# Splitting the recurrent step of a two-layer residual RNN into two output halves, each with its own PSUM bank and its own semaphore counts

A Trainium2 kernel in raw Bass, reviewed for correctness before it was run.

## The reference

~~~python
import numpy as np
import jax
import jax.numpy as jnp
def _softmax(x, axis=-1):
    return jax.nn.softmax(x, axis=axis)
def _gelu(x):
    return jax.nn.gelu(x, approximate=True)
def _silu(x):
    return jax.nn.silu(x)
def _sigmoid(x):
    return jax.nn.sigmoid(x)
def _layernorm(x, axis=-1, eps=1e-05):
    m = jnp.mean(x, axis=axis, keepdims=True)
    v = jnp.var(x, axis=axis, keepdims=True)
    return (x - m) / jnp.sqrt(v + eps)
def _scatter_add(tgt, idx, src, axis=0):
    return tgt.at[idx].add(src)
def _segment_sum(src, seg, n):
    return jax.ops.segment_sum(src, seg, n)
kernel_name = 'mk_cond_resid_d2_seqx_r2_609f6d'
def setup_inputs(seed: int=0):
    np.random.seed(seed)
    _w = jnp.asarray
    def _rec_inputs():
        import jax
        import jax.numpy as jnp
        _rk = jax.random.key(seed)
        x = -0.000125 + 0.9999 * jax.random.normal(jax.random.fold_in(_rk, 1), (2, 2048, 512), jnp.float32)
        _lenS = 2048 - jax.random.randint(jax.random.fold_in(_rk, 7), (2,), 0, max(1, 2048 // 4) + 1, jnp.int32)
        _lenS2 = 2048 - jax.random.randint(jax.random.fold_in(_rk, 8), (2,), 0, max(1, 2048 // 4) + 1, jnp.int32)
        cond_1024 = -0.00493535 + 1.00056 * jax.random.normal(jax.random.fold_in(_rk, 11), (2, 512), jnp.float32)
        return (x, cond_1024)
    x, cond_1024 = _rec_inputs()
    def _L0_cond_setup():
        import jax, jax.numpy as jnp
        import numpy as np
        N, T, D, H = (64, 256, 512, 512)
        key = jax.random.key(seed)
        k1, k2, k3, k4 = jax.random.split(key, 4)
        x = jax.random.normal(k1, (N, T, D), dtype=jnp.float32)
        h0 = jax.random.normal(k2, (N, H), dtype=jnp.float32)
        Wx = jax.random.normal(k3, (D, H), dtype=jnp.float32) / np.sqrt(D)
        Wh = jax.random.normal(k4, (H, H), dtype=jnp.float32) / np.sqrt(H)
        b = jnp.zeros((H,), dtype=jnp.float32)
        return {'x': x, 'h0': h0, 'Wx': Wx, 'Wh': Wh, 'b': b}
    _L0_cond_all = _L0_cond_setup()
    _L0_cond_in = {k: v for k, v in _L0_cond_all.items() if k in ('Wx', 'Wh', 'b')}
    del _L0_cond_all
    def _L1_cond_setup():
        import jax, jax.numpy as jnp
        import numpy as np
        N, T, D, H = (64, 256, 512, 512)
        key = jax.random.key(seed)
        k1, k2, k3, k4 = jax.random.split(key, 4)
        x = jax.random.normal(k1, (N, T, D), dtype=jnp.float32)
        h0 = jax.random.normal(k2, (N, H), dtype=jnp.float32)
        Wx = jax.random.normal(k3, (D, H), dtype=jnp.float32) / np.sqrt(D)
        Wh = jax.random.normal(k4, (H, H), dtype=jnp.float32) / np.sqrt(H)
        b = jnp.zeros((H,), dtype=jnp.float32)
        return {'x': x, 'h0': h0, 'Wx': Wx, 'Wh': Wh, 'b': b}
    _L1_cond_all = _L1_cond_setup()
    _L1_cond_in = {k: v for k, v in _L1_cond_all.items() if k in ('Wx', 'Wh', 'b')}
    del _L1_cond_all
    return {'x': x, 'cond_1024': cond_1024, 'L0_cond_Wx': _L0_cond_in['Wx'], 'L0_cond_Wh': _L0_cond_in['Wh'], 'L0_cond_b': _L0_cond_in['b'], 'L1_cond_Wx': _L1_cond_in['Wx'], 'L1_cond_Wh': _L1_cond_in['Wh'], 'L1_cond_b': _L1_cond_in['b']}
def reference(x, cond_1024, L0_cond_Wx, L0_cond_Wh, L0_cond_b, L1_cond_Wx, L1_cond_Wh, L1_cond_b):
    import jax
    import jax.numpy as jnp
    def _L0_cond_ref(x, h0, Wx, Wh, b):
        import jax, jax.numpy as jnp
        import numpy as np
        N, T, D, H = (64, 256, 512, 512)
        xW = jnp.einsum('ntd,dh->nth', x, Wx) + b
        xW_t = jnp.swapaxes(xW, 0, 1)
        def step(prev_h, xw):
            next_h = jnp.tanh(prev_h @ Wh + xw)
            return (next_h, next_h)
        _, h_t = jax.lax.scan(step, h0, xW_t)
        return jnp.swapaxes(h_t, 0, 1)
    def _L1_cond_ref(x, h0, Wx, Wh, b):
        import jax, jax.numpy as jnp
        import numpy as np
        N, T, D, H = (64, 256, 512, 512)
        xw = jnp.einsum('ntd,dh->nth', x, Wx) + b
        def step(prev_h, xw_t):
            next_h = jnp.tanh(prev_h @ Wh + xw_t)
            return (next_h, next_h)
        _, hs = jax.lax.scan(step, h0, jnp.swapaxes(xw, 0, 1))
        return jnp.swapaxes(hs, 0, 1)
    x = x + _L0_cond_ref(x, cond_1024, L0_cond_Wx, L0_cond_Wh, L0_cond_b)
    x = x + _L1_cond_ref(x, cond_1024, L1_cond_Wx, L1_cond_Wh, L1_cond_b)
    return x
_drawn_inputs = setup_inputs
def setup_inputs(seed=0):
    import zlib
    import numpy as np
    out = dict(_drawn_inputs(seed))
    spreads = {'L0_cond_b': (0.0, 0.1), 'L1_cond_b': (0.0, 0.1)}
    factors = {'cond_1024': 3.199}
    for name, (base, spread) in spreads.items():
        noise = np.random.default_rng([zlib.crc32(name.encode()), seed]).standard_normal(out[name].shape)
        drawn = base * np.exp(spread * noise) if base else spread * noise
        out[name] = jnp.asarray(drawn.astype(out[name].dtype))
    for name, factor in factors.items():
        out[name] = (out[name] * factor).astype(out[name].dtype)
    return out
~~~

## The kernel before

This version passed the check below.

~~~python
import concourse.bass as bass
from concourse import mybir
from contextlib import ExitStack
def residual_rnn_pair(nc, x_t, cond_t, wx0, wh0, b0, wx1, wh1, b1, out_t):
    fp32 = mybir.dt.float32
    fp16 = mybir.dt.float16
    ALU = mybir.AluOpType
    ACT = mybir.ActivationFunctionType
    AX = mybir.AxisListType
    P = 128
    D = wx0.shape[0]
    M = D // P
    B = cond_t.shape[1] // M
    U = 8
    CW = M * U * B
    C = x_t.shape[1] // CW
    S = 2
    HI, LO = 0, 1
    L = (0, 1)
    WSCALE = 4096.0
    BPARTS = 3
    STORES = [64, 64, 64, 32, 16, 8, 4, 3, 1]
    assert sum(STORES) == C
    B_STEPS = len(L) * (3 * BPARTS - 1)
    wx, wh, bias = (wx0, wx1), (wh0, wh1), (b0, b1)
    with ExitStack() as ctx:
        def sb(name, shape, dt):
            return ctx.enter_context(nc.sbuf_tensor(name, shape, dt))
        def sem(name):
            return ctx.enter_context(nc.semaphore(name))
        def per_layer(make, name, *args):
            return [make(f"{name}{l}", *args) for l in L]
        X = sb("X", [P, C * CW], fp32)
        cond = sb("cond", [P, M * B], fp32)
        w_f32 = {(kind, l): sb(f"w_f32_{kind}{l}", [P, M, D], fp32) for l in L for kind in ("x", "h")}
        w_part = {(kind, l): sb(f"w_part_{kind}{l}", [P, M, S, D], fp16) for l in L for kind in ("x", "h")}
        b_f32 = per_layer(sb, "b_f32_", [P, P], fp32)
        b_rest = per_layer(sb, "b_rest_", [P, P], fp32)
        b_tmp = per_layer(sb, "b_tmp_", [P, P], fp16)
        b_part = per_layer(sb, "b_part_", [P, P], fp16)
        b_select = sb("b_select", [P, M, U * B], fp16)
        x_part = per_layer(sb, "x_part_", [P, M, S, U * B], fp16)
        h_part = per_layer(sb, "h_part_", [P, M, S, B], fp16)
        h_chunk = per_layer(sb, "h_chunk_", [P, M, U, B], fp32)
        z_sum = per_layer(sb, "z_sum_", [P, M, B], fp32)
        Z = [ctx.enter_context(nc.psum_tensor(f"Z{l}", [P, 512], fp32)) for l in L]
        z_chunk = [z[:, 0:M * S * U * B].rearrange("p (m s u b) -> p m s u b", m=M, s=S, u=U) for z in Z]
        cond_loaded = sem("cond_loaded")
        x_first_loaded = sem("x_first_loaded")
        x_rest_loaded = sem("x_rest_loaded")
        b_loaded = per_layer(sem, "b_loaded_")
        wx_loaded = per_layer(sem, "wx_loaded_")
        wh_loaded = per_layer(sem, "wh_loaded_")
        b_zeroed = sem("b_zeroed")
        select_step = sem("select_step")
        wx_hi = per_layer(sem, "wx_hi_")
        wh_hi = per_layer(sem, "wh_hi_")
        wx_ready = per_layer(sem, "wx_ready_")
        wh_ready = per_layer(sem, "wh_ready_")
        b_step = sem("b_step")
        h0_hi = sem("h0_hi")
        x_hi = per_layer(sem, "x_hi_")
        x_ready = per_layer(sem, "x_ready_")
        proj_done = per_layer(sem, "proj_done_")
        z_ready = per_layer(sem, "z_ready_")
        sum_ready = per_layer(sem, "sum_ready_")
        tanh_done = per_layer(sem, "tanh_done_")
        h_ready = per_layer(sem, "h_ready_")
        h_used = per_layer(sem, "h_used_")
        pool_waited = sem("pool_waited")
        stored = sem("stored")
        block = ctx.enter_context(nc.Block())
        FIRST = 2 * CW
        @block.sync
        def _(sp):
            sp.dma_start(cond[:, :], cond_t).then_inc(cond_loaded, 16)
            sp.dma_start(X[:, 0:FIRST], x_t[:, 0:FIRST]).then_inc(x_first_loaded, 16)
            sp.wait_ge(b_zeroed, 1)
            for l in L:
                for part in range(BPARTS):
                    sp.dma_start(b_f32[l][32 * part:32 * part + M, :],
                                 bias[l].rearrange("(m p) -> m p", p=P)).then_inc(b_loaded[l], 16)
            sp.dma_start(w_f32["x", 0][:, :, :], wx0.rearrange("(k p) n -> p k n", p=P)).then_inc(wx_loaded[0], 16)
            sp.dma_start(w_f32["h", 0][:, :, :], wh0.rearrange("(k p) n -> p k n", p=P)).then_inc(wh_loaded[0], 16)
            sp.dma_start(w_f32["x", 1][:, :, :], wx1.rearrange("(k p) n -> p k n", p=P)).then_inc(wx_loaded[1], 16)
            sp.dma_start(w_f32["h", 1][:, :, :], wh1.rearrange("(k p) n -> p k n", p=P)).then_inc(wh_loaded[1], 16)
            sp.dma_start(X[:, FIRST:], x_t[:, FIRST:]).then_inc(x_rest_loaded, 16)
            c = 0
            for n in STORES:
                sp.wait_ge(h_used[1], c + n)
                sp.dma_start(out_t[:, c * CW:(c + n) * CW], X[:, c * CW:(c + n) * CW]).then_inc(stored, 16)
                c += n
            sp.wait_ge(stored, 16 * len(STORES))
        @block.gpsimd
        def _(pool):
            nc.gpsimd.memset(b_select[:, :, :], 0.0).then_inc(select_step, 1)
            for part in range(BPARTS):
                pool.wait_ge(select_step, part + 1)
                nc.gpsimd.affine_select(out=b_select[:, :, :], in_=b_select[:, :, :], compare_op=ALU.not_equal,
                                        fill=WSCALE, base=-32 * part, pattern=[[-1, M], [0, U * B]],
                                        channel_multiplier=1).then_inc(select_step, 1)
            def chunk(c):
                return X[:, bass.ds(c * CW, CW)].rearrange("p (m n) -> p m n", m=M)
            def wait_apart(what, value):
                pool.wait_ge(what, value)
                pool.sem_inc(pool_waited, 1)
            def split_x(l, c):
                nc.gpsimd.tensor_copy(x_part[l][:, :, HI, :], chunk(c)).then_inc(x_hi[l], 1)
                wait_apart(x_hi[l], c + 1)
                nc.gpsimd.tensor_tensor(x_part[l][:, :, LO, :], chunk(c), x_part[l][:, :, HI, :],
                                        ALU.subtract).then_inc(x_ready[l], 1)
            def add_states(l, c):
                nc.gpsimd.tensor_tensor(chunk(c), chunk(c), h_chunk[l][:, :, :, :].rearrange("p m u b -> p m (u b)"),
                                        ALU.add).then_inc(h_used[l], 1)
            def turn(c, split0=True, layer0=True, layer1=True):
                if split0:
                    wait_apart(proj_done[0], c + 1)
                    split_x(0, c + 1)
                if layer0:
                    wait_apart(tanh_done[0], U * c + U)
                    add_states(0, c)
                    if not isinstance(c, int) or c >= 1:
                        wait_apart(proj_done[1], c)
                    wait_apart(h_used[0], c + 1)
                    split_x(1, c)
                if layer1:
                    wait_apart(tanh_done[1], U * c)
                    add_states(1, c - 1)
            pool.wait_ge(x_first_loaded, 16)
            split_x(0, 0)
            turn(0, layer1=False)
            pool.wait_ge(x_rest_loaded, 16)
            with pool.Fori(1, C - 1) as c:
                turn(c)
            turn(C - 1, split0=False)
            turn(C, split0=False, layer0=False)
        @block.scalar
        def _(act):
            for l in L:
                for kind, loaded, done in (("x", wx_loaded, wx_hi), ("h", wh_loaded, wh_hi)):
                    act.wait_ge(loaded[l], 16)
                    nc.scalar.activation(w_part[kind, l][:, :, HI, :], w_f32[kind, l][:, :, :], ACT.Copy,
                                         scale=WSCALE).then_inc(done[l], 1)
            def step(l, c, u):
                act.wait_ge(sum_ready[l], c * U + u + 1)
                if u == 0 and (not isinstance(c, int) or c >= 1):
                    act.wait_ge(h_used[l], c)
                nc.scalar.activation(h_part[l][:, :, HI, :], z_sum[l][:, :, :], ACT.Tanh, scale=1.0 / WSCALE)
                nc.scalar.activation(h_chunk[l][:, :, u, :], z_sum[l][:, :, :], ACT.Tanh,
                                     scale=1.0 / WSCALE).then_inc(tanh_done[l], 1)
            for u in range(U):
                step(0, 0, u)
            with act.Fori(1, C) as c:
                for u in range(U):
                    step(0, c, u)
                    step(1, c - 1, u)
            for u in range(U):
                step(1, C - 1, u)
        @block.vector
        def _(dve):
            for l in L:
                nc.vector.memset(b_f32[l][:, :], 0.0)
                last = nc.vector.memset(b_part[l][:, :], 0.0)
            last.then_inc(b_zeroed, 1)
            dve.wait_ge(cond_loaded, 16)
            start = cond[:, :].rearrange("p (m b) -> p m b", m=M)
            for l in L:
                nc.vector.tensor_copy(h_part[l][:, :, HI, :], start).then_inc(h0_hi, 1)
            for l in L:
                dve.wait_ge(h0_hi, l + 1)
                nc.vector.tensor_tensor(h_part[l][:, :, LO, :], start, h_part[l][:, :, HI, :],
                                        ALU.subtract).then_inc(h_ready[l], 1)
            bs = 0
            for l in L:
                dve.wait_ge(b_loaded[l], 16 * BPARTS)
                rest = b_f32[l]
                for part in range(BPARTS):
                    nc.vector.tensor_copy(b_tmp[l][:, :], rest[:, :]).then_inc(b_step, 1)
                    bs += 1
                    dve.wait_ge(b_step, bs)
                    rows = slice(32 * part, 32 * part + M)
                    nc.vector.tensor_copy(b_part[l][rows, :], b_tmp[l][rows, :]).then_inc(b_step, 1)
                    bs += 1
                    if part < BPARTS - 1:
                        nc.vector.tensor_tensor(b_rest[l][:, :], rest[:, :], b_tmp[l][:, :],
                                                ALU.subtract).then_inc(b_step, 1)
                        bs += 1
                        dve.wait_ge(b_step, bs)
                        rest = b_rest[l]
            assert bs == B_STEPS
            for l in L:
                for kind, hi, done in (("x", wx_hi, wx_ready), ("h", wh_hi, wh_ready)):
                    dve.wait_ge(hi[l], 1)
                    nc.vector.scalar_tensor_tensor(
                        out=w_part[kind, l][:, :, LO, :], in0=w_f32[kind, l][:, :, :], scalar=WSCALE,
                        in1=w_part[kind, l][:, :, HI, :], op0=ALU.mult, op1=ALU.subtract).then_inc(done[l], 1)
            def step(l, c, u):
                dve.wait_ge(z_ready[l], c * U + u + 1)
                nc.vector.tensor_reduce(z_sum[l][:, :, :], z_chunk[l][:, :, :, u, :].rearrange("p m s b -> p m b s"),
                                        AX.X, ALU.add).then_inc(sum_ready[l], 1)
                dve.wait_ge(tanh_done[l], c * U + u + 1)
                nc.vector.tensor_tensor(h_part[l][:, :, LO, :], h_chunk[l][:, :, u, :], h_part[l][:, :, HI, :],
                                        ALU.subtract).then_inc(h_ready[l], 1)
            for u in range(U):
                step(0, 0, u)
            with dve.Fori(1, C) as c:
                for u in range(U):
                    step(0, c, u)
                    step(1, c - 1, u)
            for u in range(U):
                step(1, C - 1, u)
        @block.tensor
        def _(pe):
            def project(l, c):
                pe.wait_ge(x_ready[l], c + 1)
                pe.wait_ge(h_ready[l], c * U + 1)
                nc.tensor.matmul(z_chunk[l][:, :, HI, :, :].rearrange("p m u b -> p m (u b)"), b_part[l][:, :],
                                 b_select[:, :, :], start=True, stop=False, skip_group_check=True)
                for m in range(M):
                    for k in range(M):
                        for w in range(S):
                            last = nc.tensor.matmul(
                                Z[l][:, m * S * U * B:(m + 1) * S * U * B],
                                w_part["x", l][:, k, w, m * P:(m + 1) * P],
                                x_part[l][:, k, :, :].rearrange("p s n -> p (s n)"),
                                start=False, stop=False, skip_group_check=True)
                last.then_inc(proj_done[l], 1)
            def step(l, c, u):
                pe.wait_ge(h_ready[l], c * U + u + 1)
                for m in range(M):
                    for k in range(M):
                        for w in range(S):
                            last = nc.tensor.matmul(
                                z_chunk[l][:, m, :, u, :], w_part["h", l][:, k, w, m * P:(m + 1) * P],
                                h_part[l][:, k, :, :], start=False, stop=True, skip_group_check=True)
                last.then_inc(z_ready[l], 1)
            pe.wait_ge(select_step, 1 + BPARTS)
            pe.wait_ge(b_step, B_STEPS)
            pe.wait_ge(wx_ready[0], 1)
            project(0, 0)
            pe.wait_ge(wh_ready[0], 1)
            for u in range(U):
                step(0, 0, u)
            pe.wait_ge(wx_ready[1], 1)
            pe.wait_ge(wh_ready[1], 1)
            with pe.Fori(1, C) as c:
                project(0, c)
                step(0, c, 0)
                project(1, c - 1)
                step(1, c - 1, 0)
                for u in range(1, U):
                    step(0, c, u)
                    step(1, c - 1, u)
            project(1, C - 1)
            for u in range(U):
                step(1, C - 1, u)
def kernel(x, cond_1024, L0_cond_Wx, L0_cond_Wh, L0_cond_b, L1_cond_Wx, L1_cond_Wh, L1_cond_b):
    import numpy as np
    import concourse.bacc as bacc
    from concourse.bass_utils import run_bass_kernel_spmd
    P, U = 128, 8
    x, cond = np.asarray(x), np.asarray(cond_1024)
    B, T, D = x.shape
    M, C = D // P, T // U
    x_t = x.reshape(B, C, U, M, P).transpose(4, 1, 3, 2, 0).reshape(P, -1)
    cond_t = cond.reshape(B, M, P).transpose(2, 1, 0).reshape(P, -1)
    arrays = {"x_t": x_t, "cond_t": cond_t, "wx0": L0_cond_Wx, "wh0": L0_cond_Wh, "b0": L0_cond_b,
              "wx1": L1_cond_Wx, "wh1": L1_cond_Wh, "b1": L1_cond_b}
    arrays = {name: np.ascontiguousarray(a) for name, a in arrays.items()}
    nc = bacc.Bacc("TRN2", target_bir_lowering=False, num_devices=1)
    ins = [nc.dram_tensor(name, a.shape, mybir.dt.from_np(a.dtype), kind="ExternalInput").ap()
           for name, a in arrays.items()]
    out_t = nc.dram_tensor("out_t", x_t.shape, mybir.dt.float32, kind="ExternalOutput").ap()
    residual_rnn_pair(nc, *ins, out_t)
    r = run_bass_kernel_spmd(nc, [arrays], core_ids=[0])
    got = r.results[0]["out_t"]
    return np.ascontiguousarray(got.reshape(P, C, M, U, B).transpose(4, 1, 3, 2, 0).reshape(B, T, D))
~~~

## The change

The change shortens the serial chain of each recurrent step by cutting the 512 hidden units into two halves of two 128-row blocks. Each layer now has two PSUM tensors, one per half, so VectorE can reduce the first half while TensorE is still finishing the second. The recurrent matmuls run over the first half of the contraction for both output halves, then over the second half. In this way the next step can begin as soon as the first half of the new state is ready. Semaphores that counted steps now count half-steps through `halves(c, u, h)`.

~~~diff
--- before.py
+++ after.py
@@ -15,8 +15,10 @@
     CW = M * U * B
     C = x_t.shape[1] // CW
     S = 2
     HI, LO = 0, 1
+    H = 2
+    MH = M // H
     L = (0, 1)
     WSCALE = 4096.0
     BPARTS = 3
     STORES = [64, 64, 64, 32, 16, 8, 4, 3, 1]
@@ -42,10 +44,11 @@
         x_part = per_layer(sb, "x_part_", [P, M, S, U * B], fp16)
         h_part = per_layer(sb, "h_part_", [P, M, S, B], fp16)
         h_chunk = per_layer(sb, "h_chunk_", [P, M, U, B], fp32)
         z_sum = per_layer(sb, "z_sum_", [P, M, B], fp32)
-        Z = [ctx.enter_context(nc.psum_tensor(f"Z{l}", [P, 512], fp32)) for l in L]
-        z_chunk = [z[:, 0:M * S * U * B].rearrange("p (m s u b) -> p m s u b", m=M, s=S, u=U) for z in Z]
+        Z = [[ctx.enter_context(nc.psum_tensor(f"Z{l}_{h}", [P, 512], fp32)) for h in range(H)] for l in L]
+        z_chunk = [[z[:, 0:MH * S * U * B].rearrange("p (m s u b) -> p m s u b", m=MH, s=S, u=U) for z in zs]
+                   for zs in Z]
         cond_loaded = sem("cond_loaded")
         x_first_loaded = sem("x_first_loaded")
         x_rest_loaded = sem("x_rest_loaded")
         b_loaded = per_layer(sem, "b_loaded_")
@@ -68,8 +71,12 @@
         h_ready = per_layer(sem, "h_ready_")
         h_used = per_layer(sem, "h_used_")
         pool_waited = sem("pool_waited")
         stored = sem("stored")
+        def half(h):
+            return slice(h * MH, (h + 1) * MH)
+        def halves(c, u, h):
+            return c * (H * U) + (H * u + h + 1)
         block = ctx.enter_context(nc.Block())
         FIRST = 2 * CW
         @block.sync
         def _(sp):
@@ -116,16 +123,16 @@
                 if split0:
                     wait_apart(proj_done[0], c + 1)
                     split_x(0, c + 1)
                 if layer0:
-                    wait_apart(tanh_done[0], U * c + U)
+                    wait_apart(tanh_done[0], c * (H * U) + H * U)
                     add_states(0, c)
                     if not isinstance(c, int) or c >= 1:
                         wait_apart(proj_done[1], c)
                     wait_apart(h_used[0], c + 1)
                     split_x(1, c)
                 if layer1:
-                    wait_apart(tanh_done[1], U * c)
+                    wait_apart(tanh_done[1], c * (H * U))
                     add_states(1, c - 1)
             pool.wait_ge(x_first_loaded, 16)
             split_x(0, 0)
             turn(0, layer1=False)
@@ -141,14 +148,16 @@
                     act.wait_ge(loaded[l], 16)
                     nc.scalar.activation(w_part[kind, l][:, :, HI, :], w_f32[kind, l][:, :, :], ACT.Copy,
                                          scale=WSCALE).then_inc(done[l], 1)
             def step(l, c, u):
-                act.wait_ge(sum_ready[l], c * U + u + 1)
                 if u == 0 and (not isinstance(c, int) or c >= 1):
                     act.wait_ge(h_used[l], c)
-                nc.scalar.activation(h_part[l][:, :, HI, :], z_sum[l][:, :, :], ACT.Tanh, scale=1.0 / WSCALE)
-                nc.scalar.activation(h_chunk[l][:, :, u, :], z_sum[l][:, :, :], ACT.Tanh,
-                                     scale=1.0 / WSCALE).then_inc(tanh_done[l], 1)
+                for h in range(H):
+                    act.wait_ge(sum_ready[l], halves(c, u, h))
+                    nc.scalar.activation(h_part[l][:, half(h), HI, :], z_sum[l][:, half(h), :], ACT.Tanh,
+                                         scale=1.0 / WSCALE)
+                    nc.scalar.activation(h_chunk[l][:, half(h), u, :], z_sum[l][:, half(h), :], ACT.Tanh,
+                                         scale=1.0 / WSCALE).then_inc(tanh_done[l], 1)
             for u in range(U):
                 step(0, 0, u)
             with act.Fori(1, C) as c:
                 for u in range(U):
@@ -167,10 +176,11 @@
             for l in L:
                 nc.vector.tensor_copy(h_part[l][:, :, HI, :], start).then_inc(h0_hi, 1)
             for l in L:
                 dve.wait_ge(h0_hi, l + 1)
-                nc.vector.tensor_tensor(h_part[l][:, :, LO, :], start, h_part[l][:, :, HI, :],
-                                        ALU.subtract).then_inc(h_ready[l], 1)
+                for h in range(H):
+                    nc.vector.tensor_tensor(h_part[l][:, half(h), LO, :], start[:, half(h), :],
+                                            h_part[l][:, half(h), HI, :], ALU.subtract).then_inc(h_ready[l], 1)
             bs = 0
             for l in L:
                 dve.wait_ge(b_loaded[l], 16 * BPARTS)
                 rest = b_f32[l]
@@ -194,14 +204,17 @@
                     nc.vector.scalar_tensor_tensor(
                         out=w_part[kind, l][:, :, LO, :], in0=w_f32[kind, l][:, :, :], scalar=WSCALE,
                         in1=w_part[kind, l][:, :, HI, :], op0=ALU.mult, op1=ALU.subtract).then_inc(done[l], 1)
             def step(l, c, u):
-                dve.wait_ge(z_ready[l], c * U + u + 1)
-                nc.vector.tensor_reduce(z_sum[l][:, :, :], z_chunk[l][:, :, :, u, :].rearrange("p m s b -> p m b s"),
-                                        AX.X, ALU.add).then_inc(sum_ready[l], 1)
-                dve.wait_ge(tanh_done[l], c * U + u + 1)
-                nc.vector.tensor_tensor(h_part[l][:, :, LO, :], h_chunk[l][:, :, u, :], h_part[l][:, :, HI, :],
-                                        ALU.subtract).then_inc(h_ready[l], 1)
+                for h in range(H):
+                    dve.wait_ge(z_ready[l], halves(c, u, h))
+                    nc.vector.tensor_reduce(z_sum[l][:, half(h), :],
+                                            z_chunk[l][h][:, :, :, u, :].rearrange("p m s b -> p m b s"),
+                                            AX.X, ALU.add).then_inc(sum_ready[l], 1)
+                for h in range(H):
+                    dve.wait_ge(tanh_done[l], halves(c, u, h))
+                    nc.vector.tensor_tensor(h_part[l][:, half(h), LO, :], h_chunk[l][:, half(h), u, :],
+                                            h_part[l][:, half(h), HI, :], ALU.subtract).then_inc(h_ready[l], 1)
             for u in range(U):
                 step(0, 0, u)
             with dve.Fori(1, C) as c:
                 for u in range(U):
@@ -212,29 +225,37 @@
         @block.tensor
         def _(pe):
             def project(l, c):
                 pe.wait_ge(x_ready[l], c + 1)
-                pe.wait_ge(h_ready[l], c * U + 1)
-                nc.tensor.matmul(z_chunk[l][:, :, HI, :, :].rearrange("p m u b -> p m (u b)"), b_part[l][:, :],
-                                 b_select[:, :, :], start=True, stop=False, skip_group_check=True)
-                for m in range(M):
-                    for k in range(M):
-                        for w in range(S):
-                            last = nc.tensor.matmul(
-                                Z[l][:, m * S * U * B:(m + 1) * S * U * B],
-                                w_part["x", l][:, k, w, m * P:(m + 1) * P],
-                                x_part[l][:, k, :, :].rearrange("p s n -> p (s n)"),
-                                start=False, stop=False, skip_group_check=True)
+                pe.wait_ge(h_ready[l], c * (H * U) + H)
+                for h in range(H):
+                    nc.tensor.matmul(z_chunk[l][h][:, :, HI, :, :].rearrange("p m u b -> p m (u b)"),
+                                     b_part[l][:, :], b_select[:, half(h), :],
+                                     start=True, stop=False, skip_group_check=True)
+                    for m in range(MH):
+                        mm = h * MH + m
+                        for k in range(M):
+                            for w in range(S):
+                                last = nc.tensor.matmul(
+                                    Z[l][h][:, m * S * U * B:(m + 1) * S * U * B],
+                                    w_part["x", l][:, k, w, mm * P:(mm + 1) * P],
+                                    x_part[l][:, k, :, :].rearrange("p s n -> p (s n)"),
+                                    start=False, stop=False, skip_group_check=True)
                 last.then_inc(proj_done[l], 1)
             def step(l, c, u):
-                pe.wait_ge(h_ready[l], c * U + u + 1)
-                for m in range(M):
-                    for k in range(M):
-                        for w in range(S):
-                            last = nc.tensor.matmul(
-                                z_chunk[l][:, m, :, u, :], w_part["h", l][:, k, w, m * P:(m + 1) * P],
-                                h_part[l][:, k, :, :], start=False, stop=True, skip_group_check=True)
-                last.then_inc(z_ready[l], 1)
+                for hk in range(H):
+                    for h in range(H):
+                        if hk == 0:
+                            pe.wait_ge(h_ready[l], halves(c, u, h))
+                        for m in range(MH):
+                            mm = h * MH + m
+                            for k in range(hk * MH, (hk + 1) * MH):
+                                for w in range(S):
+                                    last = nc.tensor.matmul(
+                                        z_chunk[l][h][:, m, :, u, :], w_part["h", l][:, k, w, mm * P:(mm + 1) * P],
+                                        h_part[l][:, k, :, :], start=False, stop=True, skip_group_check=True)
+                        if hk == H - 1:
+                            last.then_inc(z_ready[l], 1)
             pe.wait_ge(select_step, 1 + BPARTS)
             pe.wait_ge(b_step, B_STEPS)
             pe.wait_ge(wx_ready[0], 1)
             project(0, 0)
~~~

## The check

The check is the build for the chip, then a run in the instruction-level simulator with its race detector on. The run must end, and the outputs must be finite and agree with the reference within bounds. The ways it can end:

A. it passes
B. a data race: two accesses to the same memory (SBUF, PSUM or DRAM) that nothing orders, a PSUM bank conflict among them
C. a semaphore race: a wait that different increments can meet, or an increment or clear that is not ordered with a wait and can change what the wait sees
D. deadlock or hang: instructions wait on each other for ever, whether the build finds the cycle, the simulator stops, or the run times out
E. NaN or inf turns up in an output or on the way
F. wrong values: finite, but they differ from the reference by more than the check allows
G. a read of memory that was never written or still holds another tile's data, or an access out of bounds
H. the build refuses the kernel: no space, an operand or instruction that the hardware rules do not allow, or a check of the builder such as low-precision accumulation
I. the chip stops the program with an error

## The review, before the run

Sizes: M=4, B=2, U=8, C=256, H=2, MH=2. Each `z_chunk[l][h]` covers 64 fp32 columns of a full-bank [128, 512] tensor, so four of the eight banks are used.

**h_part reuse (highest risk).** ScalarE now overwrites half 0 while TensorE may still be in the same step.
- `z_ready` for h=0 is raised after the groups (hk,h) = (0,0), (0,1), (1,0). Only (1,1) is left, and it reads `k in range(2, 4)`.
- ScalarE's write of half 0 touches bytes 0–3 and 8–11 of each partition, and VectorE's LO write touches 4–7 and 12–15. The remaining matmuls read bytes 16–31, so even bounding ranges do not meet.
- Half 1 is written only after `sum_ready` for h=1, which follows the last matmul.
- With hk as the inner loop this would race; as written, every half-0 read precedes the first increment.

**Early start of the next step.** Group (0,0) waits for `halves(c,u,0)` and reads only k=0,1. Meanwhile ScalarE and VectorE may still write half 1 at bytes 16–31. Group (0,1) waits for h=1, and that wait also covers both hk=1 groups.

**PSUM banks.**
- Bank h is written again only after `h_ready` for half h. That increment follows `tanh_done`, `sum_ready` and the reduce of the same bank.
- The wait at (0,1) therefore protects bank 1 as well as ordering later reads of state half 1.
- While VectorE reduces bank 0, TensorE writes bank 1 or the other layer's banks.
- `project` waits for `c * (H * U) + H`, so both halves of the previous chunk have been reduced.

**Accumulate bits.** Each bank has its own `start=True` bias matmul. The Trainium skill's PSUM page says such a matmul clears the bits of the whole bank but not its data. The LO columns are then overwritten by the first x matmul, and the HI columns are added to. Separate banks keep one half's clear away from the other's sums.

**Counts.**
- `h_ready` starts with 2 and gains 2 per step. Step (c,u) needs 16c+2u+1 and then 16c+2u+2, exactly the previous step's two subtractions.
- `z_ready`, `sum_ready` and `tanh_done` gain 2 per step, so half h of step (c,u) is number 16c+2u+h+1, which is `halves`.
- GpSimd waits for 16c+16 on layer 0 and 16c on layer 1; the last is 4096, equal to the total.
- Each of these semaphores has one incrementing engine, in order.

**Deadlock.** ScalarE's `h_used` wait moved ahead of `sum_ready`, but both were already required before the first activation. `h_used[0] >= c` needs chunk c-1's tanh results, which ScalarE has already issued. VectorE's reduce, reduce, subtract, subtract order matches ScalarE: the second reduce needs only TensorE, which has passed its state waits.

**Other buffers.** `z_sum` halves are bytes 0–15 and 16–31. A half is rewritten only after the `tanh_done` of its previous use. `h_chunk` halves are bytes 0–127 and 128–255. GpSimd reads them after all 16 increments, and ScalarE's next chunk waits for `h_used`. `x_part` is still released by `proj_done`, after the last matmul of both halves.

**Indices.** `b_select[:, half(h), :]` is [P,2,16], matching its output; columns 2 and 3 select bias rows 32*part+2 and +3. Weight columns use `mm = h * MH + m`, while the bank uses local `m`. The reduce maps [P,2,2,2] to [P,2,2].

**Numerics.** Each output element still accumulates bias, x terms, then k=0..3 with w inside. The sums should match the earlier version.

**Build.** The loop bodies hold about twice as many register-valued waits, but each value is used briefly. Semaphore values rise to 4098.

Least trusted: the order of the four matmul groups in `step` on TensorE, because the overlap of `h_part` writes and reads rests on it. The byte ranges and increments close it.

A 92%, B 3%, C 1%, D 1%, E 0.3%, F 1%, G 0.4%, H 1%, I 0.3%.
Forecast: A.

## The result

The version passed the check.

## Which parts matter

Each of these was run through the same check:

- the change without its part at lines 127 to 150 (from `wait_apart(tanh_done[1], U * c)`) of the kernel before: failed with a data race ("RaceCondition: Single-core race (core 0) / READ(z_sum_0) without proper synchronization with prior op WRITE(z_sum_0) which is DVE instruction #32, but this READ is only synchronized with DVE instructions through #31. / Prior Instruction I-403 : DVE TensorReduce wait:S[z_ready_0]>=2 out=[dt.float32@z_sum_0_set+4:[[8, 128], [1, 4]]] in=[dt.float32@Z0_1_set:[[512, 128], [32, 2], [1, 2], [16, 2]]] op=AluOpType.add axis=AxisListType.X  update:S[sum_ready_0]++1")

## Why

The version passed, and its run showed no read or write left unordered. The riskiest new overlap is on `h_part`. ScalarE may now overwrite half 0 of the state while TensorE is still inside the same step.

TensorE runs its matmul groups as (hk,h) = (0,0), (0,1), (1,0), (1,1). The first `last.then_inc(z_ready[l], 1)` comes with (1,0), under `if hk == H - 1:`. Only (1,1) is left then, and its `for k in range(hk * MH, (hk + 1) * MH)` reads k = 2 and 3, bytes 16–31 of each partition. The writes let loose by that increment go to half 0, bytes 0–15. Half 1 is written only behind the second increment. With `h` outside and `hk` inside, group (1,0) in (h,hk) order would read k = 0 and 1 after the first increment, against ScalarE's write (not run).

In the other direction, group (0,0) of the next step starts after `halves(c, u, 0)` and reads only k = 0 and 1, while half 1 may still be in writing. Group (0,1) waits for the second half before any group reads k = 2 or 3.

Each PSUM bank has its own chain from reader to next writer. The reduce of bank h raises `sum_ready`, ScalarE answers with `tanh_done`, VectorE's subtract raises `h_ready`, and TensorE waits on that. `project` waits for both halves with `c * (H * U) + H`. Had the two halves stayed in one bank, VectorE could have read it while TensorE wrote it. The Trainium skill's PSUM page calls that a collision even at different columns (not run here).

The counts must change at once on every engine that waits on them, and the one run with a part left out bears on this. It put back the older ScalarE `step`, together with the older layer-1 GpSimd wait, beside the new VectorE `step`. ScalarE's first step then waited for `sum_ready[0]` at 1 and read all of `z_sum`. VectorE now reaches 1 after the first half only.

The tool named the unordered writer as the TensorReduce with "wait:S[z_ready_0]>=2" and "out=[dt.float32@z_sum_0_set+4:[[8, 128], [1, 4]]]". Since `halves(0, 0, 1)` is 2, that is the second-half reduce of layer 0's first step, writing elements 4–7. In the passing version `act.wait_ge(sum_ready[l], halves(c, u, h))` pairs each ScalarE read of `half(h)` with the reduce of that same half.

The GpSimd waits double for the same reason. Layer 1 needs `c * (H * U)`; with `U * c` that wait at c = 1 would be met after 8 half-steps, four steps. The turn's earlier wait for `tanh_done[0]` at 32 covers ScalarE's work through step (1, 0, 6), so `add_states(1, 0)` could still read `h_chunk` before step (1, 0, 7) has written it. That older wait was put back only along with ScalarE's code, and the tool stopped on `z_sum`, so its own effect is not settled.

The values hold because each output element receives the same terms in the same order: bias, the x products, then k = 0 to 3 with w inside. Each bank also gets its own `start=True` bias matmul.

The evidence does not settle which of the other changed places are needed, nor whether the change saves time.

## On a chip

The recurrence runs 2048 steps through `ACT.Tanh`, which by the Trainium skill's ScalarE page is a table fit with a budget of 4 ULP; nothing shown says that the simulator evaluates the same table, so agreement with the reference on a chip stays open. The gain from overlapping the halves is also unmeasured; nothing shown gives a time for either version.

## The review in hindsight

The forecast of A was right. The deciding step was the `h_part` analysis: it listed the four matmul groups in code order, placed the first `z_ready` after (1,0), and showed that the remaining reads, bytes 16–31, do not meet the writes to half 0.

The run with a part left out bears out a line the review kept short: "half h of step (c,u) is number 16c+2u+h+1, which is `halves`". A ScalarE wait left in whole steps broke exactly that pairing, and the reported output at element 4 agrees with the stated `z_sum` byte ranges.

One step was thinner than it looked. The deadlock argument names, for `h_used[0] >= c`, the tanh results of chunk c-1 and no other wait. GpSimd must also pass earlier waits to get there, among them `tanh_done[1]` at 16(c-2) in turn c-2 and `proj_done[0]` at c in turn c-1. Both are met by work issued before ScalarE's step (0, c, 0), so the conclusion stands.

## What to carry to other kernels

When a producer is cut into pieces that each raise the same semaphore, recompute every wait on that semaphore on every engine. A wait still counted in whole steps can be met too early, as ScalarE's read of `z_sum` was in the run with its part left out. Where a result is released before the whole step ends, list the instructions still to come and compare the bytes they read or write with the bytes the release allows others to read or overwrite. Give pieces that are written and read at the same time separate PSUM banks, since the skill's collision rule goes by bank and quadrant, not by address.
